# A change to a kernel

A Trainium2 kernel in raw Bass. Each change is traced through the code before it is run; then its result is given, and at the end why.

## The inputs

From the reference program:

~~~python
kernel_name = 'mk_adj_ffn_d2_adj_r2_2ae07b'
~~~

The reference program's inputs, by name, type and shape:

~~~text
x: float32 [10000, 128]
adj: float32 [10000, 10000]
L0_gnn_item_feat: float32 [10000, 128]
L0_gnn_W_item: float32 [128, 128]
L0_gnn_b_item: float32 [128]
L0_gnn_W_user: float32 [128, 128]
L0_gnn_b_user: float32 [128]
L0_ffn_W_ih: float32 [512, 128]
L0_ffn_W_hh: float32 [512, 128]
L0_ffn_b_ih: float32 [512]
L0_ffn_b_hh: float32 [512]
L0_ffn_W_lin: float32 [2, 128]
L0_ffn_b_lin: float32 [2]
L0_ffn_fw_att: float32 [1, 128]
L0_ffn_bw_att: float32 [1, 128]
L1_gnn_W: float32 [128, 128]
L1_ffn_W_fx: float32 [512, 128]
L1_ffn_b_fx: float32 [512]
L1_ffn_W_x: float32 [512, 128]
L1_ffn_b_x: float32 [512]
L1_ffn_W_slice: float32 [64, 64]
L1_ffn_b_slice: float32 [64]
L1_ffn_temperature: float32 [1, 8, 1, 1]
L1_ffn_hy_in_w: float32 [1168, 512]
L1_ffn_hy_conv_w: float32 [640, 3]
L1_ffn_hy_conv_b: float32 [640]
L1_ffn_hy_dt_bias: float32 [8]
L1_ffn_hy_A_log: float32 [8]
L1_ffn_hy_D: float32 [8]
L1_ffn_hy_fcD_w: float32 [8, 512]
L1_ffn_hy_norm_w: float32 [512]
L1_ffn_hy_out_w: float32 [512, 512]
L1_ffn_out_w: float32 [128, 512]
L1_ffn_out_b: float32 [128]
~~~

## The kernel

This version passes the check below. Parts that the changes do not touch are left out, as marked.

~~~python
from contextlib import ExitStack
import numpy as np
import concourse.bass as bass
from concourse import mybir
F32 = mybir.dt.float32
I32 = mybir.dt.int32
ALU = mybir.AluOpType
ACT = mybir.ActivationFunctionType
AXX = mybir.AxisListType.X
N, D = 10000, 128
T = 125
TILES = N // T
# ... lines 13 to 17 left out
DE = D + 1
# ... lines 19 to 25 left out
def chain(engine, sem, start=0):
    count = [start]
    def link(instruction):
        count[0] = count[0] + 1
        instruction.then_inc(sem, 1)
        engine.wait_ge(sem, count[0])
    return link
# ... lines 33 to 38 left out
def setup(nc, m, W_item, b_item, W_user, b_user, W_ih, W_hh, b_ih, b_hh, gnn_w, x, item):
    with ExitStack() as c:
        sem = lambda n: c.enter_context(nc.semaphore(n))
# ... lines 42 to 53 left out
        bank = m["bank"]
# ... lines 55 to 59 left out
        def _(sp):
# ... lines 61 to 77 left out
            with sp.Fori(0, GROUPS // 2 - 1) as i:
                for k in range(2):
                    sp.wait_ge(item_turned, i * 2 + (k + 1))
                    sp.dma_start(item_in[k][:], item_view[:, bass.ds((i * 2 + 2 + k) * GROUP, GROUP), :]
# ... lines 82 to 91 left out
        def _(pe):
# ... lines 93 to 100 left out
            with pe.Fori(0, GROUPS // 2) as i:
                for k in range(2):
# ... lines 103 to 109 left out
                    nc.tensor.matmul(bank[2 + k][0:T, 0:GD], m["ones_row"][0:1, 0:T],
                                     brow[0:1].rearrange("a q d -> a (q d)"),
                                     start=True, stop=False, skip_group_check=True)
                    for q in range(GROUP):
                        t = nc.tensor.matmul(bank[2 + k][0:T, q * D:(q + 1) * D], item_t[k][:, q * T:(q + 1) * T],
                                             m["w_item"][:], start=False, stop=(q == GROUP - 1),
                                             skip_group_check=True)
# ... lines 117 to 124 left out
        def _(dve):
# ... lines 126 to 132 left out
            nc.vector.tensor_copy(m["w_ih"][:, 0:256], bank[0][:, 256:512])
            nc.vector.tensor_copy(m["w_ih"][:, 256:512], bank[1][:, 0:256])
            nc.vector.tensor_copy(m["w_hh"][:, 0:256], bank[1][:, 256:512]).then_inc(w_kept, 1)
            nc.vector.memset(m["note"][0:1, 0:1], 0.0).then_inc(item_kept, 1)
            nc.vector.tensor_copy(m["w_hh"][:, 256:512], bank[2][:, 0:256]).then_inc(w_kept, 1)
# ... lines 138 to 141 left out
            with dve.Fori(0, GROUPS // 2) as i:
                for k in range(2):
                    dve.wait_ge(item_done, i * 2 + (k + 1))
                    nc.vector.tensor_copy(items[:, bass.ds((i * 2 + k) * GROUP, GROUP), 0:D],
                                          bank[2 + k][0:T, 0:GD].rearrange("p (q d) -> p q d", d=D)
                                          ).then_inc(item_kept, 1)
def norm_stats(nc, m, tag):
    with ExitStack() as c:
        sem = lambda n: c.enter_context(nc.semaphore(n + tag))
        sb = lambda n, s: c.enter_context(nc.sbuf_tensor(n + tag, s, F32))
        stats_done, var_done, root_done, step = sem("stats_done"), sem("var_done"), sem("root_done"), sem("nstep")
# ... lines 153 to 156 left out
        def _(dve):
            with dve.Fori(0, GROUPS) as g:
                for q in range(GROUP):
                    nc.vector.bn_stats(parts[:, bass.ds(g * GROUP + q, 1), :], m["stream"][:, bass.ds(g * GROUP + q, 1), :]
                                       ).then_inc(stats_done, 1)
            dve.wait_ge(stats_done, TILES)
            link = chain(dve, step)
# ... lines 164 to 176 left out
def norm_transposed(nc, m, tag):
    with ExitStack() as c:
        sem = lambda n: c.enter_context(nc.semaphore(n + tag))
        rows_ready, turned, kept = sem("rows_ready"), sem("turned"), sem("kept")
        rows = [c.enter_context(nc.sbuf_tensor(f"rows{k}{tag}", [T, GROUP, D], F32)) for k in range(2)]
        bank = m["bank"]
        block = c.enter_context(nc.Block())
        def normalise(dve, g, k):
            for q in range(GROUP):
                i = nc.vector.tensor_scalar(rows[k][:, q, :], m["stream"][:, bass.ds(g * GROUP + q, 1), :],
                                            m["mean"][:, bass.ds(g * GROUP + q, 1)],
                                            m["rstd"][:, bass.ds(g * GROUP + q, 1)], ALU.subtract, ALU.mult)
# ... lines 189 to 211 left out
        def _(act):
            with act.Fori(0, GROUPS // 2) as i:
                for k in range(2):
                    act.wait_ge(turned, i * 2 + (k + 1))
                    nc.scalar.activation(m["wide2"][:, bass.ds((i * 2 + k) * GT, GT)], bank[k][:, 0:GT],
                                         ACT.Copy).then_inc(kept, 1)
def adjacency_pass(nc, m, adj, first):
    tag = "_a" if first else "_b"
    cols = DE if first else D
    with ExitStack() as c:
        sem = lambda n: c.enter_context(nc.semaphore(n + tag))
# ... lines 223 to 232 left out
        bank = m["bank"]
        sums = [bank[4], bank[5]]
# ... lines 235 to 238 left out
        def _(sp):
            def load(g, turn, s):
                sp.dma_start(panel[s][:], rows[:, bass.ds(g * GROUP, GROUP), bass.ds(turn * (SLOTS * PCOLS) + s * PCOLS, PCOLS)]
# ... lines 242 to 262 left out
        def _(pe):
# ... lines 264 to 275 left out
            with pe.Fori(0, GROUPS) as g:
# ... lines 277 to 279 left out
                for h in range(2):
                    nc.tensor.matmul(sums[h][0:T, 0:2 * DE], m["ones_row"][0:1, 0:T],
                                     m["open_row" if first else "zero_row"][0:1].rearrange("a q d -> a (q d)"),
                                     start=True, stop=False, skip_group_check=True)
                if first:
                    for q in range(GROUP):
                        t = nc.tensor.matmul(sums[q // 2][0:T, q % 2 * DE:q % 2 * DE + D], user[:, q * T:(q + 1) * T],
                                             m["w_user"][:], start=False, stop=False, skip_group_check=True)
                    t.then_inc(user_read, 1)
                with pe.Fori(0, TURNS) as turn:
                    for b in range(BODY):
                        if (b + AHEAD) % PB == 0:
                            s = (b + AHEAD) // PB
                            panel_ready(s % SLOTS, g * TURNS + turn + (2 if s == SLOTS else 1))
                        t = transposes(b + AHEAD)
                        pe.wait_ge(staged[b % 2], g * (TILES // 2) + turn * (BODY // 2) + (b // 2 + 1))
                        for q in range(GROUP):
                            t = nc.tensor.matmul(sums[q // 2][0:T, q % 2 * DE:q % 2 * DE + cols],
                                                 stage[b % STAGES][:, q * T:(q + 1) * T],
                                                 feats[:, bass.ds(turn * BODY + b, 1), 0:cols],
                                                 start=False, stop=False, skip_group_check=True)
                        if (b + AHEAD) % PB == PB - 1:
                            t.then_inc(panel_read, 1)
                for h in range(2):
                    t = nc.tensor.matmul(sums[h][0:T, 0:2 * DE], m["ones_row"][0:1, 0:T],
                                         m["zero_row"][0:1].rearrange("a q d -> a (q d)"),
                                         start=False, stop=True, skip_group_check=True)
                t.then_inc(sums_done, 1)
        def evacuate(engine, which):
            def copy(n, b):
                engine.wait_ge(turned, n + 1)
                src, dst = bank[b % STAGES][0:T, 0:GT], stage[b % STAGES][:]
                if which == 0:
                    nc.vector.tensor_copy(dst, src).then_inc(staged[0], 1)
                else:
                    nc.scalar.activation(dst, src, ACT.Copy).then_inc(staged[1], 1)
            return copy
        @block.vector
        def _(dve):
            copy = evacuate(dve, 0)
            nc.vector.memset(fresh[:], 0.0).then_inc(sums_read, 1)
            with dve.Fori(0, GROUPS) as g:
                with dve.Fori(0, TURNS) as turn:
                    for b in range(0, BODY, 2):
                        copy(g * TILES + turn * BODY + b, b)
                dve.wait_ge(sums_done, g + 1)
                dve.wait_ge(added, g + 1)
                for h in range(2):
                    two = sums[h][0:T, 0:2 * DE].rearrange("p (q d) -> p q d", d=DE)
                    if first:
                        nc.vector.tensor_scalar(fresh[:, 2 * h:2 * h + 2, :], two[:, :, 0:D], 0.0, None, ALU.max)
                        i = nc.vector.tensor_copy(m["degree"][:, bass.ds(g * GROUP + 2 * h, 2)], two[:, :, D])
                    else:
                        for q in range(2):
                            i = nc.vector.tensor_scalar(fresh[:, 2 * h + q, :], two[:, q, 0:D],
                                                        m["dinv"][:, bass.ds(g * GROUP + 2 * h + q, 1)],
                                                        0.0, ALU.mult, ALU.max)
                i.then_inc(sums_read, 1)
        @block.scalar
        def _(act):
            copy = evacuate(act, 1)
            with act.Fori(0, GROUPS) as g:
                with act.Fori(0, TURNS) as turn:
                    for b in range(1, BODY, 2):
                        copy(g * TILES + turn * BODY + b, b)
        @block.gpsimd
        def _(pool):
            def add(g):
                pool.wait_ge(sums_read, g + 2)
                here = m["stream"][:, bass.ds(g * GROUP, GROUP), :]
                nc.gpsimd.tensor_tensor(here, here, fresh[:], ALU.add).then_inc(added, 1)
            if first:
                nc.gpsimd.tensor_copy(user[:], m["wide2"][:, 0:GT]).then_inc(user_staged, 1)
            nc.gpsimd.memset(m["note"][:], 0.0).then_inc(added, 1)
            with pool.Fori(1, GROUPS) as g:
                if first:
                    pool.wait_ge(user_read, g)
                    nc.gpsimd.tensor_copy(user[:], m["wide2"][:, bass.ds(g * GT, GT)]).then_inc(user_staged, 1)
                add(g - 1)
            add(GROUPS - 1)
def common(nc, c):
    sb = lambda n, s: c.enter_context(nc.sbuf_tensor(n, s, F32))
    return {
        "bank": [c.enter_context(nc.psum_tensor(f"bank{k}", [128, 512], F32)) for k in range(8)],
        "ident": sb("ident", [128, 128]),
        "stream": sb("stream", [T, TILES, D]),
        "wide1": sb("wide1", [128, TILES * DE]),
        "wide2": sb("wide2", [128, N]),
        "mean": sb("mean", [T, TILES]), "rstd": sb("rstd", [T, TILES]),
        "degree": sb("degree", [T, TILES]), "dinv": sb("dinv", [T, TILES]),
        "w_item": sb("w_item", [D, D]), "w_user": sb("w_user", [D, D]), "gnn_w": sb("gnn_w", [D, D]),
        "w_ih": sb("w_ih", [D, 512]), "w_hh": sb("w_hh", [D, 512]), "gate_b": sb("gate_b", [D, 4]),
# ... lines 372 to 380 stand in the diff
    with ExitStack() as c:
        sem = lambda n: c.enter_context(nc.semaphore(n + "_l"))
        sb = lambda n, s, d=F32: c.enter_context(nc.sbuf_tensor(n + "_l", s, d))
        ready, sweep_open, scaled = sem("ready"), sem("sweep_open"), sem("scaled")
        gates_summed = [sem(f"gates_summed{k}") for k in range(2)]
        gates_read = [sem(f"gates_read{k}") for k in range(2)]
        gates_done = [sem(f"gates_done{k}") for k in range(2)]
        parts_done = [sem(f"parts_done{k}") for k in range(2)]
        cell_done = [sem(f"cell_done{k}") for k in range(2)]
        tanh_done = [sem(f"tanh_done{k}") for k in range(2)]
        u_done = [sem(f"u_done{k}") for k in range(2)]
        marked, counted, flag_set = sem("marked"), sem("counted"), sem("flag_set")
        W = [hi - lo for lo, hi in LANES]
        pre = [sb(f"pre{k}", [D, 4, W[k]]) for k in range(2)]
        gate = [sb(f"gate{k}", [D, 4, W[k]]) for k in range(2)]
        keep = [sb(f"keep{k}", [D, W[k]]) for k in range(2)]
        put = [sb(f"put{k}", [D, W[k]]) for k in range(2)]
        tc = [sb(f"tc{k}", [D, W[k]]) for k in range(2)]
        cell = sb("cell", [D, CHUNKS])
# ... lines 400 to 407 stand in the diff
        I, F, G, O = range(4)
        block = c.enter_context(nc.Block())
# ... lines 410 to 442 stand in the diff
                act.wait_ge(cell_done[k], n + 1)
                nc.scalar.activation(tc[k][:], cell[:, lo:hi], ACT.Tanh, scale=0.5).then_inc(tanh_done[k], 1)
            def sweep(s):
                gates(0, s * STEPS)
                squash(0, s * STEPS)
                gates(1, s * STEPS)
                with act.Fori(1, STEPS) as t:
                    squash(1, s * STEPS + t - 1)
                    gates(0, s * STEPS + t)
                    squash(0, s * STEPS + t)
                    gates(1, s * STEPS + t)
# ... lines 454 to 463 stand in the diff
            link = chain(dve, ready)
            for w, gain in ((m["w_ih"], 0.5), (m["w_hh"], 0.25)):
                nc.vector.tensor_scalar(w[:, 0:2 * D], w[:, 0:2 * D], gain, None, ALU.mult)
                nc.vector.tensor_scalar(w[:, 3 * D:4 * D], w[:, 3 * D:4 * D], gain, None, ALU.mult)
            nc.vector.tensor_scalar(m["w_hh"][:, 2 * D:3 * D], m["w_hh"][:, 2 * D:3 * D], 0.5, None, ALU.mult)
            nc.vector.tensor_scalar(m["gate_b"][:, 0:2], m["gate_b"][:, 0:2], 0.5, None, ALU.mult)
            nc.vector.tensor_scalar(m["gate_b"][:, 3:4], m["gate_b"][:, 3:4], 0.5, None, ALU.mult)
            nc.vector.memset(u_before[:, :, 0], 0.0)
# ... lines 472 to 482 stand in the diff
                lo, hi = LANES[k]
                dve.wait_ge(gates_done[k], n + 1)
                nc.vector.scalar_tensor_tensor(put[k][:], gate[k][:, I, :], 1.0, gate[k][:, G, :], ALU.add, ALU.mult)
                nc.vector.scalar_tensor_tensor(keep[k][:], gate[k][:, F, :], 1.0, cell[:, lo:hi], ALU.add, ALU.mult
                                               ).then_inc(parts_done[k], 1)
                dve.wait_ge(parts_done[k], n + 1)
                nc.vector.scalar_tensor_tensor(cell[:, lo:hi], keep[k][:], 0.5, put[k][:], ALU.mult, ALU.add
                                               ).then_inc(cell_done[k], 1)
            def emit(k, n, t):
                lo, hi = LANES[k]
                dve.wait_ge(tanh_done[k], n + 1)
                nc.vector.scalar_tensor_tensor(u_now[:, lo:hi, t] if isinstance(t, int) else u_now[:, lo:hi, bass.ds(t, 1)],
                                               gate[k][:, O, :], 1.0, tc[k][:], ALU.add, ALU.mult).then_inc(u_done[k], 1)
            def sweep(s):
                nc.vector.tensor_copy(cell[:], cell_start[:]).then_inc(sweep_open, 1)
                dve.wait_ge(sweep_open, s + 1)
# ... lines 499 to 516 stand in the diff
                dve.wait_ge(u_done[1], n + s + 2)
                step = [0]
                def after(i):
                    step[0] = step[0] + 1
                    i.then_inc(scaled, 1)
                    dve.wait_ge(scaled, s * 8 + step[0])
                last = CHUNKS - 1
                after(nc.vector.tensor_tensor(near[:, 0, :], u_before[:, 1:CHUNKS, 0], u_start[:, 1:CHUNKS], ALU.subtract))
                after(nc.vector.tensor_tensor(near[:, 1, :], cell[:, 0:last], cell_start[:, 1:CHUNKS], ALU.subtract))
                after(nc.vector.tensor_tensor(near[:], near[:], near[:], ALU.mult))
                after(nc.vector.tensor_copy(u_start[:, 1:CHUNKS], u_before[:, 1:CHUNKS, 0]))
                after(nc.vector.tensor_copy(cell_start[:, 1:CHUNKS], cell[:, 0:last]))
                nc.vector.tensor_scalar(near[:], near[:], TOLERANCE * TOLERANCE, None, ALU.is_le).then_inc(marked, 1)
                dve.wait_ge(counted, s + 1)
# ... lines 531 to 543 stand in the diff
        sem = lambda n: c.enter_context(nc.semaphore(n + "_m"))
        sb = lambda n, s: c.enter_context(nc.sbuf_tensor(n + "_m", s, F32))
        loaded, prepared, thr_made, step = sem("loaded"), sem("prepared"), sem("thr_made"), sem("step")
        logits, gated, scanned, summed = sem("logits"), sem("gated"), sem("scanned"), sem("summed")
        shifted, turned, added, total_known = sem("shifted"), sem("turned"), sem("added"), sem("total_known")
        w_lin, fw, bw, b_row = sb("w_lin", [D, 2]), sb("fw", [D, 1]), sb("bw", [D, 1]), sb("b_row", [1, 2])
        w_diff, thr = sb("w_diff", [D, 128]), sb("thr", [D, 1])
        k_inc, k_own, k_total = sb("k_inc", [D, 1]), sb("k_own", [D, 1]), sb("k_total", [D, 1])
        ones = sb("ones", [D, GT])
        own = [sb(f"own{k}", [D, GT]) for k in range(2)]
        inc = [sb(f"inc{k}", [D, GT]) for k in range(2)]
        part = [sb(f"part{k}", [D, GT]) for k in range(2)]
        moved = [sb(f"moved{k}", [D, GT]) for k in range(2)]
        bank = m["bank"]
        u = m["wide1"][:, 1:N + 1]
        block = c.enter_context(nc.Block())
        @block.sync
        def _(sp):
            sp.dma_start(w_lin[:], W_lin.rearrange("l d -> d l"), allow_slow_non_contiguous=True).then_inc(loaded, 16)
            sp.dma_start(fw[:], fw_att.rearrange("a d -> d a"), allow_slow_non_contiguous=True).then_inc(loaded, 16)
            sp.dma_start(bw[:], bw_att.rearrange("a d -> d a"), allow_slow_non_contiguous=True).then_inc(loaded, 16)
            sp.dma_start(b_row[:], b_lin.rearrange("(a l) -> a l", a=1)).then_inc(loaded, 16)
        @block.tensor
        def _(pe):
            pe.wait_ge(prepared, 2)
            nc.tensor.matmul(bank[2][:, 0:1], m["ones_row"][0:1, :], b_row[0:1, 0:1],
                             start=True, stop=True).then_inc(thr_made, 1)
            with pe.Fori(0, GROUPS // 2) as i:
                for k in range(2):
                    pe.wait_ge(gated, i * 2 + (k + 1))
                    nc.tensor.matmul(bank[k][:, 0:GT], w_diff[:], u[:, bass.ds((i * 2 + k) * GT, GT)],
                                     start=True, stop=True).then_inc(logits, 1)
            with pe.Fori(0, GROUPS // 2) as i:
                for k in range(2):
                    pe.wait_ge(shifted, i * 2 + (k + 1))
                    pe.wait_ge(added, i * 2 + (k + 1))
                    for q in range(GROUP):
                        t = nc.tensor.transpose(bank[3 + k][0:T, q * D:(q + 1) * D], moved[k][:, q * T:(q + 1) * T],
                                                m["ident"][:])
                    t.then_inc(turned, 1)
        @block.vector
        def _(dve):
            link = chain(dve, step)
            dve.wait_ge(loaded, 64)
            link(nc.vector.memset(ones[:], 1.0))
            link(nc.vector.tensor_tensor(w_lin[:, 0:1], w_lin[:, 1:2], w_lin[:, 0:1], ALU.subtract))
            nc.vector.tensor_scalar(w_diff[:], ones[:, 0:128], w_lin[:, 0:1], None, ALU.mult).then_inc(prepared, 1)
            link(nc.vector.tensor_tensor(b_row[0:1, 0:1], b_row[0:1, 0:1], b_row[0:1, 1:2], ALU.subtract))
            nc.vector.tensor_scalar(b_row[0:1, 0:1], b_row[0:1, 0:1], 2.0, None, ALU.mult).then_inc(prepared, 1)
            link(nc.vector.tensor_tensor(k_inc[:], fw[:], bw[:], ALU.subtract))
            nc.vector.tensor_scalar(k_inc[:], k_inc[:], 0.5, None, ALU.mult)
            nc.vector.tensor_scalar(k_own[:], fw[:], -0.5, None, ALU.mult)
            nc.vector.tensor_scalar(k_total[:], bw[:], 0.5, None, ALU.mult)
            nc.vector.memset(inc[1][:], 0.0)
            dve.wait_ge(thr_made, 1)
            link(nc.vector.tensor_copy(thr[:], bank[2][:, 0:1]))
            dve.sem_inc(gated, 2)
            dve.sem_inc(added, 2)
            with dve.Fori(0, GROUPS // 2) as i:
                for k in range(2):
                    n = i * 2 + k
                    here = u[:, bass.ds(n * GT, GT)]
                    dve.wait_ge(logits, n + 1)
                    nc.vector.scalar_tensor_tensor(own[k][:], bank[k][:, 0:GT], thr[:], here, ALU.is_gt, ALU.mult
                                                   ).then_inc(gated, 1)
                    dve.wait_ge(gated, n + 3)
                    nc.vector.tensor_tensor_scan(inc[k][:], ones[:], own[k][:], inc[1 - k][:, GT - 1:GT], ALU.mult, ALU.add
                                                 ).then_inc(scanned, 1)
                    dve.wait_ge(scanned, n + 1)
                    nc.vector.scalar_tensor_tensor(part[k][:], inc[k][:], k_inc[:], here, ALU.mult, ALU.add
                                                   ).then_inc(summed, 1)
                    dve.wait_ge(summed, 2 * n + 1)
                    nc.vector.scalar_tensor_tensor(here, own[k][:], k_own[:], part[k][:], ALU.mult, ALU.add
                                                   ).then_inc(summed, 1)
            nc.vector.tensor_tensor(k_total[:], k_total[:], inc[1][:, GT - 1:GT], ALU.mult).then_inc(total_known, 1)
            with dve.Fori(0, GROUPS // 2) as i:
                for k in range(2):
                    n = i * 2 + k
                    dve.wait_ge(turned, n + 1)
                    here = m["stream"][:, bass.ds(n * GROUP, GROUP), :]
# ... lines 624 to 626 left out
        def _(act):
            act.wait_ge(total_known, 1)
            with act.Fori(0, GROUPS // 2) as i:
                for k in range(2):
                    n = i * 2 + k
                    act.wait_ge(added, n + 1)
                    nc.scalar.activation(moved[k][:], u[:, bass.ds(n * GT, GT)], ACT.Identity, bias=k_total[:]
                                         ).then_inc(shifted, 1)
def graph_features(nc, m):
    with ExitStack() as c:
        sem = lambda n: c.enter_context(nc.semaphore(n + "_f"))
        sb = lambda n, s: c.enter_context(nc.sbuf_tensor(n + "_f", s, F32))
        rooted, step, rows_ready, turned, kept, made, stored = (
            sem("rooted"), sem("step"), sem("rows_ready"), sem("turned"), sem("kept"), sem("made"), sem("stored"))
# ... lines 641 to 643 left out
        bank = m["bank"]
# ... lines 645 to 647 left out
        def _(dve):
            link = chain(dve, step)
            dve.wait_ge(rooted, 1)
            inverse_root(nc, link, m["dinv"][:], root[:], m["degree"][:], spare[:])
            def normalise(g, k):
                for q in range(GROUP):
                    i = nc.vector.tensor_scalar(rows[k][:, q, :], m["stream"][:, bass.ds(g * GROUP + q, 1), :],
                                                m["mean"][:, bass.ds(g * GROUP + q, 1)],
                                                m["rstd"][:, bass.ds(g * GROUP + q, 1)], ALU.subtract, ALU.mult)
                i.then_inc(rows_ready, 1)
            def store(g, k):
                dve.wait_ge(made, g + 1)
                scale = m["dinv"][:, bass.ds(g * GROUP, GROUP)].rearrange("p (q a) -> p q a", a=1).to_broadcast([T, GROUP, D])
                nc.vector.tensor_tensor(feats[:, bass.ds(g * GROUP, GROUP), 0:D],
# ... lines 662 to 672 left out
        def _(pe):
            def work(n, k, free):
# ... lines 675 to 681 left out
                for q in range(GROUP):
                    t = nc.tensor.matmul(bank[2 + k][0:T, q * D:(q + 1) * D], norm_t[k][:, q * T:(q + 1) * T], m["gnn_w"][:],
                                         start=(q == 0), stop=(q == GROUP - 1), skip_group_check=True)
# ... lines 685 to 697 left out
HEADS, HP, SL = 8, 64, 64
HID = HEADS * HP
HS = HEADS * SL
KC = HID // 128
def slice_weights(nc, m, W_fx, b_fx, W_x, b_x, W_slice, b_slice, temperature, fcD_w, hy_in_w, hy_out_w, out_w):
    with ExitStack() as c:
        sem = lambda n: c.enter_context(nc.semaphore(n + "_w"))
        sb = lambda n, s: c.enter_context(nc.sbuf_tensor(n + "_w", s, F32))
        loaded, turned, kept, step, temp_ready, temp_made, products = (
            sem("loaded"), sem("turned"), sem("kept"), sem("step"), sem("temp_ready"), sem("temp_made"), sem("products"))
# ... lines 708 to 712 left out
        bank = m["bank"]
# ... lines 714 to 743 left out
        def _(pe):
            pe.wait_ge(loaded, 16 * (loads + HEADS))
            for n, (dst, src, r, cc) in enumerate(turns):
# ... lines 747 to 752 left out
            for h in range(HEADS):
                nc.tensor.matmul(bank[5][:, h * SL:(h + 1) * SL], x_raw[:, h, :], m["s_t"][:],
                                 start=(h == 0), stop=(h == HEADS - 1), skip_group_check=True)
            for h in range(HEADS):
                i = nc.tensor.matmul(bank[6][0:1, h * SL:(h + 1) * SL], bx[:, h:h + 1], m["s_t"][:],
                                     start=(h == 0), stop=(h == HEADS - 1), skip_group_check=True)
            i.then_inc(products, 1)
        @block.vector
        def _(dve):
            for n, (dst, src, r, cc) in enumerate(turns):
                dve.wait_ge(turned, n + 1)
                nc.vector.tensor_copy(dst, bank[n % 4][0:cc, 0:r]).then_inc(kept, 1)
            link = chain(dve, step)
# ... lines 766 to 775 left out
def slice_tokens(nc, m, scratch):
    with ExitStack() as c:
        sem = lambda n: c.enter_context(nc.semaphore(n + "_s"))
# ... lines 779 to 791 left out
        bank = m["bank"]
# ... lines 793 to 810 left out
        def _(dve):
            for k in range(2):
                nc.vector.memset(rows[k][:, :, D:DE], 1.0)
            def normalise(g, k):
                wait_from(dve, w_turned, (g - 1) * GROUP)
                for q in range(GROUP):
                    i = nc.vector.tensor_scalar(rows[k][:, q, 0:D], m["stream"][:, bass.ds(g * GROUP + q, 1), :],
                                                m["mean"][:, bass.ds(g * GROUP + q, 1)],
                                                m["rstd"][:, bass.ds(g * GROUP + q, 1)], ALU.subtract, ALU.mult)
# ... lines 820 to 828 left out
            def tile(n, k, q, nothing_before):
                b = q % 2
                sums = bank[2 + b][0:T, :].rearrange("p (h g) -> p h g", g=SL)
                dve.wait_ge(logits, n + 1)
                nc.vector.tensor_reduce(peak[b][:], sums, AXX, ALU.max).then_inc(maxed, 1)
                dve.wait_ge(maxed, n + 1)
                nc.vector.tensor_tensor(less[b][:], sums, wide(peak[b]), ALU.subtract).then_inc(lessened, 1)
# ... lines 836 to 872 left out
        def _(sp):
            with sp.Fori(0, GROUPS) as g:
                for q in range(GROUP):
                    b = q % 2
                    sp.wait_ge(w_kept, g * GROUP + (q + 1))
                    sp.dma_start(scratch[bass.ds(g * GROUP + q, 1)].rearrange("a p c -> p (a c)"),
# ... lines 879 to 882 left out
        def _(pe):
            zeros = m["zero_row"][0:1].rearrange("a q d -> a (q d)")
            for h in range(2):
                nc.tensor.matmul(bank[6 + h][:, 0:2 * DE], m["ones_row"][0:1, :], zeros, start=True, stop=False,
                                 skip_group_check=True)
# ... lines 888 to 892 left out
            def apply(n, k, q):
# ... lines 894 to 896 left out
                for r in range(KC):
                    nc.tensor.matmul(bank[6 + r // 2][:, r % 2 * DE:(r % 2 + 1) * DE], flat[:, r * 128:(r + 1) * 128],
                                     rows[k][:, q, :], start=False, stop=False, skip_group_check=True)
# ... lines 900 to 925 left out
            for h in range(2):
                nc.tensor.matmul(bank[6 + h][:, 0:2 * DE], m["ones_row"][0:1, :], zeros, start=False, stop=True,
                                 skip_group_check=True)
def mixer(nc, m, hy_conv_w, hy_conv_b, hy_dt_bias, hy_A_log, hy_D, hy_norm_w):
    with ExitStack() as c:
        sem = lambda n: c.enter_context(nc.semaphore(n + "_x"))
        sb = lambda n, s: c.enter_context(nc.sbuf_tensor(n + "_x", s, F32))
        loaded, pe_done, dve_done, act_done, step, dt_step = (
            sem("loaded"), sem("pe_done"), sem("dve_done"), sem("act_done"), sem("step"), sem("dt_step"))
# ... lines 935 to 937 left out
        sums, sums_t, n_row, n_col = sb("sums", [128, KC, DE]), sb("sums_t", [D, HS]), sb("n_row", [1, HS]), sb("n_col", [S, HEADS])
# ... lines 939 to 952 left out
        bank = m["bank"]
# ... lines 954 to 969 left out
        def _(pe):
            mm, turn = nc.tensor.matmul, nc.tensor.transpose
            loose = dict(skip_group_check=True)
            pe.wait_ge(dve_done, 1)
            for k in range(KC):
                i = turn(bank[0][:, k * 128:(k + 1) * 128], sums[:, k, 0:D], ident[:])
            for k in range(KC):
                i = mm(bank[1][0:1, k * 128:(k + 1) * 128], sums[:, k, D:DE], ident[:], start=(k == 0), stop=True, **loose)
# ... lines 978 to 1061 left out
        def _(dve):
            v = nc.vector
            link = chain(dve, step)
            wide = lambda t: t.rearrange("p (h a) -> p h a", a=1).to_broadcast([S, HEADS, HP])
            v.tensor_copy(sums[:, 0:2, :], bank[6][:, 0:2 * DE].rearrange("p (q d) -> p q d", d=DE))
            v.tensor_copy(sums[:, 2:4, :], bank[7][:, 0:2 * DE].rearrange("p (q d) -> p q d", d=DE)).then_inc(dve_done, 1)
# ... lines 1068 to 1098 left out
            dve.sem_inc(dve_done, 1)
# ... lines 1100 to 1130 left out
            dve.sem_inc(dve_done, 1)
# ... lines 1132 to 1149 left out
            dve.sem_inc(dve_done, 1)
# ... lines 1151 to 1160 left out
def gather_out(nc, m, scratch, out_b, out):
    with ExitStack() as c:
        sem = lambda n: c.enter_context(nc.semaphore(n + "_o"))
# ... lines 1164 to 1168 left out
        bank = m["bank"]
# ... lines 1170 to 1172 left out
        def _(sp):
            for q in range(GROUP):
                sp.dma_start(b_row[0:1, q, :], out_b.rearrange("(a d) -> a d", a=1)).then_inc(row_loaded, 16)
            def load(g, k):
                sp.dma_start(weight[k][:], scratch[bass.ds(g * GROUP, GROUP)].rearrange("t p c -> p t c")).then_inc(w_loaded[k], 16)
# ... lines 1178 to 1184 left out
        def _(pe):
            pe.wait_ge(row_loaded, 16 * GROUP)
            def work(g, i, k, free):
# ... lines 1188 to 1190 left out
                nc.tensor.matmul(bank[k][0:T, 0:GD], m["ones_row"][0:1, 0:T], b_row[0:1].rearrange("a q d -> a (q d)"),
                                 start=True, stop=False, skip_group_check=True)
                for q in range(GROUP):
                    for r in range(KC):
                        t = nc.tensor.matmul(bank[k][0:T, q * D:(q + 1) * D], weight[k][:, q, r * T:(r + 1) * T],
                                             m["proj"][:, r, :], start=False, stop=(r == KC - 1), skip_group_check=True)
# ... lines 1197 to 1203 left out
        def _(dve):
            with dve.Fori(0, GROUPS // 2) as i:
                for k in range(2):
                    g = i * 2 + k
                    dve.wait_ge(products, g + 1)
                    here = m["stream"][:, bass.ds(g * GROUP, GROUP), :]
# ... lines 1210 to 1212 left out
        def _(act):
            with act.Fori(0, GROUPS) as g:
                act.wait_ge(added, g + 1)
                act.dma_start(out_view[:, bass.ds(g * GROUP, GROUP), :], m["stream"][:, bass.ds(g * GROUP, GROUP), :]
# ... lines 1217 to 1254 left out
def kernel(**inputs):
# ... lines 1256 to 1259 left out
    for name in NAMES:
        a = np.ascontiguousarray(inputs[name])
# ... lines 1262 to 1268 left out
~~~

## The check

Each version is built for the chip and then run in the instruction-level simulator with its race detector on. The run must end, and the outputs must be finite and agree with the reference within bounds. A version can fail by a data race, a semaphore race, a deadlock, NaN or inf, wrong values, a read of memory that it has not written, or a refusal by the build. The simulator fills memory that was never written with NaN and refuses most reads of bytes that still belong to an earlier tile.

## Change 1, to the kernel above

~~~diff
--- before.py
+++ after.py
@@ -372,9 +372,9 @@
         "ones_row": sb("ones_row", [1, 128]), "zero_row": sb("zero_row", [1, 2, DE]),
         "open_row": sb("open_row", [1, 2, DE]), "note": sb("note", [1, 2]),
     }
-CHUNKS = 125
+CHUNKS = 200
 STEPS = N // CHUNKS
-LANES = [(0, 63), (63, CHUNKS)]
+LANES = [(0, CHUNKS // 2), (CHUNKS // 2, CHUNKS)]
 TOLERANCE = 1e-6
 SURE = 2
 def lstm(nc, m):
@@ -400,8 +400,8 @@
         cell_start, u_start = sb("cell_start", [D, CHUNKS]), sb("u_start", [D, CHUNKS])
         near = sb("near", [D, 2, CHUNKS - 1])
         ones_col, total, flag = sb("ones_col", [D, 1]), sb("total", [1, 1]), sb("flag", [1, 1], I32)
-        sums = [m["bank"][0], m["bank"][1]]
-        tally = m["bank"][2]
+        sums = [[m["bank"][0], m["bank"][1]], [m["bank"][2], m["bank"][3]]]
+        tally = m["bank"][4]
         inputs = m["wide2"][:].rearrange("p (c l) -> p c l", l=STEPS)
         u_before = m["wide1"][:, 0:N].rearrange("p (c l) -> p c l", l=STEPS)
         u_now = m["wide1"][:, 1:N + 1].rearrange("p (c l) -> p c l", l=STEPS)
@@ -410,33 +410,39 @@
         @block.tensor
         def _(pe):
             def sweep(s):
-                with pe.Fori(0, STEPS) as t:
-                    for k, (lo, hi) in enumerate(LANES):
-                        bank = sums[k][:, 0:4 * W[k]].rearrange("p (g c) -> p g c", g=4)
-                        pe.wait_ge(gates_read[k], s * STEPS + t + 1)
-                        for g in range(4):
-                            nc.tensor.matmul(bank[:, g, :], m["w_ih"][:, g * D:(g + 1) * D], inputs[:, lo:hi, bass.ds(t, 1)],
-                                             start=(g == 0), stop=False, skip_group_check=True)
-                        pe.wait_ge(u_done[k], s * (STEPS + 1) + t + 1)
-                        for g in range(4):
-                            i = nc.tensor.matmul(bank[:, g, :], m["w_hh"][:, g * D:(g + 1) * D],
-                                                 u_before[:, lo:hi, bass.ds(t, 1)],
-                                                 start=False, stop=(g == 3), skip_group_check=True)
-                        i.then_inc(gates_summed[k], 1)
+                with pe.Fori(0, STEPS // 2) as pair:
+                    for odd in range(2):
+                        t = pair * 2 + odd
+                        for k, (lo, hi) in enumerate(LANES):
+                            bank = sums[k][odd][:, 0:4 * W[k]].rearrange("p (g c) -> p g c", g=4)
+                            for g in range(4):
+                                nc.tensor.matmul(bank[:, g, :], m["w_ih"][:, g * D:(g + 1) * D],
+                                                 inputs[:, lo:hi, bass.ds(t, 1)],
+                                                 start=(g == 0), stop=False, skip_group_check=True)
+                            pe.wait_ge(u_done[k], s * (STEPS + 1) + t + 1)
+                            for g in range(4):
+                                i = nc.tensor.matmul(bank[:, g, :], m["w_hh"][:, g * D:(g + 1) * D],
+                                                     u_before[:, lo:hi, bass.ds(t, 1)],
+                                                     start=False, stop=(g == 3), skip_group_check=True)
+                            i.then_inc(gates_summed[k], 1)
                 pe.wait_ge(marked, s + 1)
                 nc.tensor.matmul(tally[0:1, 0:2 * (CHUNKS - 1)], ones_col[:], near[:].rearrange("p a c -> p (a c)"),
                                  start=True, stop=True).then_inc(counted, 1)
             with pe.Fori(0, SURE) as s:
                 sweep(s)
-            pe.wait_ge(flag_set, SURE)
+            pe.wait_ge(flag_set, 1)
             unsettled = pe.value_load(flag[0:1, 0:1])
             with pe.If(unsettled > 0):
-                with pe.Fori(SURE, CHUNKS) as s:
+                sweep(SURE)
+            pe.wait_ge(flag_set, 2)
+            still_unsettled = pe.value_load(flag[0:1, 0:1])
+            with pe.If(still_unsettled > 0):
+                with pe.Fori(SURE + 1, CHUNKS) as s:
                     sweep(s)
         @block.scalar
         def _(act):
             def gates(k, n):
-                act.wait_ge(gates_read[k], n + 2)
+                act.wait_ge(gates_read[k], n + 1)
                 nc.scalar.activation(gate[k][:], pre[k][:], ACT.Tanh).then_inc(gates_done[k], 1)
             def squash(k, n):
                 lo, hi = LANES[k]
@@ -454,10 +460,14 @@
                 squash(1, s * STEPS + (STEPS - 1))
             with act.Fori(0, SURE) as s:
                 sweep(s)
-            act.wait_ge(flag_set, SURE)
+            act.wait_ge(flag_set, 1)
             unsettled = act.value_load(flag[0:1, 0:1])
             with act.If(unsettled > 0):
-                with act.Fori(SURE, CHUNKS) as s:
+                sweep(SURE)
+            act.wait_ge(flag_set, 2)
+            still_unsettled = act.value_load(flag[0:1, 0:1])
+            with act.If(still_unsettled > 0):
+                with act.Fori(SURE + 1, CHUNKS) as s:
                     sweep(s)
         @block.vector
         def _(dve):
@@ -472,11 +482,9 @@
             nc.vector.memset(cell_start[:], 0.0)
             nc.vector.memset(u_start[:], 0.0)
             link(nc.vector.memset(ones_col[:], 1.0))
-            dve.sem_inc(gates_read[0], 1)
-            dve.sem_inc(gates_read[1], 1)
-            def take(k, n):
+            def take(k, n, odd):
                 dve.wait_ge(gates_summed[k], n + 1)
-                bank = sums[k][:, 0:4 * W[k]].rearrange("p (g c) -> p g c", g=4)
+                bank = sums[k][odd][:, 0:4 * W[k]].rearrange("p (g c) -> p g c", g=4)
                 bias = m["gate_b"][:].rearrange("p (g a) -> p g a", a=1).to_broadcast([D, 4, W[k]])
                 nc.vector.tensor_tensor(pre[k][:], bank, bias, ALU.add).then_inc(gates_read[k], 1)
             def update(k, n):
@@ -499,18 +507,22 @@
                 dve.sem_inc(u_done[0], 1)
                 dve.sem_inc(u_done[1], 1)
                 n = s * STEPS
-                take(0, n)
+                take(0, n, 0)
                 update(0, n)
-                take(1, n)
+                take(1, n, 0)
                 emit(0, n, 0)
-                with dve.Fori(1, STEPS) as t:
+                def step_of(t, odd):
                     n = s * STEPS + t
                     update(1, n - 1)
-                    take(0, n)
+                    take(0, n, odd)
                     emit(1, n - 1, t - 1)
                     update(0, n)
-                    take(1, n)
+                    take(1, n, odd)
                     emit(0, n, t)
+                with dve.Fori(0, STEPS // 2 - 1) as pair:
+                    step_of(pair * 2 + 1, 1)
+                    step_of(pair * 2 + 2, 0)
+                step_of(STEPS - 1, 1)
                 n = s * STEPS + (STEPS - 1)
                 update(1, n)
                 emit(1, n, STEPS - 1)
@@ -531,13 +543,16 @@
                 after(nc.vector.tensor_reduce(total[:], tally[0:1, 0:2 * last], AXX, ALU.add))
                 after(nc.vector.tensor_scalar(total[:], total[:], -1.0, float(2 * last * D), ALU.mult, ALU.add))
                 after(nc.vector.tensor_copy(flag[:], total[:]))
-                dve.sem_inc(flag_set, 1)
             with dve.Fori(0, SURE) as s:
                 sweep(s)
-            dve.wait_ge(flag_set, SURE)
+            dve.sem_inc(flag_set, 1)
             unsettled = dve.value_load(flag[0:1, 0:1])
             with dve.If(unsettled > 0):
-                with dve.Fori(SURE, CHUNKS) as s:
+                sweep(SURE)
+            dve.sem_inc(flag_set, 1)
+            still_unsettled = dve.value_load(flag[0:1, 0:1])
+            with dve.If(still_unsettled > 0):
+                with dve.Fori(SURE + 1, CHUNKS) as s:
                     sweep(s)
 def mix(nc, m, W_lin, b_lin, fw_att, bw_att):
     with ExitStack() as c:
~~~

### Trace

**Step 1, hunks in order.**
- Constants: CHUNKS 125→200, so STEPS 80→50. LANES become (0,100) and (100,200), and W=[100,100].
- PSUM names: `sums` becomes two banks per lane, [0,1] and [2,3]. `tally` moves from bank 2 to bank 4.
- `pe` sweep: steps run in pairs, the bank is picked by `odd`, and `pe.wait_ge(gates_read[k], ...)` is removed. The tail becomes two tests of `flag`, on `flag_set` 1 and 2.
- `act`: the `gates` wait changes from n+2 to n+1, and the tail has the same two tests.
- `dve` setup: the two `dve.sem_inc(gates_read[...], 1)` lines are removed, and `take` gets `odd`.
- `dve` sweep: a pair loop with `step_of`, and a last step on its own.
- `dve` tail: `sem_inc(flag_set, 1)` moves out of the sweep, and `dve.wait_ge(flag_set, SURE)` is removed.

**Step 2, shapes and space.** A lane view is 4*100=400 fp32, or 1600 B, inside one 2048 B bank. The tally is 2*199=398 fp32, or 1592 B, also inside one bank. SBUF grows by 1200 B each for the `pre` and `gate` pairs, 300 B each for the `keep`, `put` and `tc` pairs, `cell`, `cell_start` and `u_start`, and 600 B for `near`. That is 4800 B. The three big common buffers take 40960+41280+40000 B, so this growth is small. The 3-D views use l=50, and 200*50=10000 fits `wide2` and both `wide1` windows.

**Step 3, does the DVE visit the same steps and banks as PE?** PE runs pair 0..24, t=0..49, with odd=t%2. DVE runs `take(0, n, 0)` and `take(1, n, 0)` for t=0. Its loop has pair 0..23: the first trip gives t=1 (odd 1) and t=2 (odd 0), a middle trip with pair 11 gives t=23 and 24, and the last gives t=47 and 48. Then `step_of(STEPS - 1, 1)` takes t=49 from the odd bank. The parities agree on all fifty steps. In `emit`, t is an integer at 0, 48 and 49 and an expression elsewhere; both branches exist.

**Step 4, can PE overwrite a bank before `take` has read it?** At step t PE writes `sums[k][t%2]`, last read by `take(k, t-2)`. Before that, in step t-1, PE passed `u_done[k] >= s*51 + t`. The sweep opening brings the count to s*51+1, and emit j brings it to s*51+j+2, so the wait needs emit t-2. That emit waits for tanh, which waits for cell, which waits for `gates_done`, which ACT raises after `gates_read` of `take(k, t-2)`. The reuse inside a sweep is ordered. For t=0 and t=1 of the next sweep, PE has passed `pe.wait_ge(marked, s + 1)`, raised after all takes of the sweep. This part of the removed wait is replaced.

**Step 5, ACT's new threshold.** With no opening increment, `take(k, n)` raises `gates_read[k]` to n+1, and `act.wait_ge(gates_read[k], n + 1)` is that take. `gate[k]` cannot be rewritten under `emit(k, n)`, since the next take needs `gates_summed[k]` at n+2, which inside a sweep needs that emit's `u_done`. Thresholds and increments match.

**Step 6, what else did the removed PE wait protect?** In the old code the first PE instruction of the phase waited for `gates_read[k] >= 1`. That first unit came from `dve.sem_inc(gates_read[0], 1)` and its twin for lane 1. They stood after `link(nc.vector.memset(ones_col[:], 1.0))`, which is after

`nc.vector.tensor_scalar(w[:, 0:2 * D], w[:, 0:2 * D], gain, None, ALU.mult)`

for w = `m["w_ih"]`, and after the matching write of columns 3D:4D. So the unit also told PE that the input weights had been halved.

In the new code PE's first instruction, at s=0, pair=0, odd=0, k=0, g=0, is

`nc.tensor.matmul(bank[:, g, :], m["w_ih"][:, g * D:(g + 1) * D], inputs[:, lo:hi, bass.ds(t, 1)], ...)`

and nothing precedes it in `def _(pe)`: the diff prints that function from its head, with `sweep` followed by `with pe.Fori(0, SURE) as s`. The first wait is `pe.wait_ge(u_done[k], s * (STEPS + 1) + t + 1)`, after the four input matmuls.

Could another wait order them? `ready` is used by DVE's own chain only. The block's opening comes before both engines' streams and cannot order a DVE write inside the block with a PE read inside it. The Trainium skill's architecture page states that engines run in parallel and meet only through semaphores. So g=0, 1 and 3 of lane 0, step 0 read columns 0:128, 128:256 and 384:512 of `w_ih` while DVE rewrites those same bytes in place. Nothing orders the read with the write: a data race on SBUF, on every schedule.

**Step 7, are the other operands affected?** `w_hh` and `u_before` are read after the `u_done` wait, whose first increment DVE issues at the sweep opening, after the chained `ones_col` memset. `gate_b` is read by DVE itself. `near` and `ones_col` follow `marked`. Lane 1's first matmuls stand after PE's lane 0 `u_done` wait, so only lane 0's first four matmuls are exposed, and of them g=2 reads columns that are not scaled in `w_ih`.

**Step 8, the flag.** The last `after` waits for `scaled` at s*8+8 (five calls plus three), so `flag` is written before `dve.sem_inc(flag_set, 1)` and before DVE's own `value_load`; the removed DVE wait is not missed. In `sweep(SURE)` the flag is rewritten only after PE raised `counted` and ACT raised `tanh_done` in that sweep, both after their first loads. If `unsettled` is 0, the second load sees the same 0 and all three engines skip. Counts for s=2, then s=3 onward, continue without a gap.

**Step 9, weighing.** Bank reuse, thresholds and branching hold. The removed opening increment also carried the order "scaled `w_ih` before PE reads it", and no remaining wait carries it. The values could differ too, since the first step may use unscaled gate weights, but the race detector should meet the unordered access first. The forecast is a data race between DVE's scaling of `w_ih` and PE's first input matmuls.

Verdict before the run: it fails with a data race (chance of passing: 4 in 100).

### Result

The version failed with a data race.

~~~text
RaceCondition: Single-core race (core 0)
READ(w_ih) without proper synchronization with prior op WRITE(w_ih) which is DVE instruction #1259, but this READ is only synchronized with DVE instructions through #1258.
Prior Instruction I-2129 : DVE TensorScalarPtr out=[dt.float32@w_ih_set:[[512, 128], [1, 256]]] in=[dt.float32@w_ih_set:[[512, 128], [1, 256]], 0.5] op0=AluOpType.mult reverse0=False op1=AluOpType.bypass reverse1=False apply_transpose=False is_tensor_scalar_addr=False is_scalar_tensor_tensor=False is_tensor_tensor_scan=False negate_second_output=False 
Current Instruction I-1735 :  PE Matmult out=[dt.float32@bank0_set:[[512, 128], [1, 100]]] in=[dt.float32@wide2_set:R[PE_tmp_1733][[10000, 128], [50, 100]], dt.float32@w_ih_set:[[512, 128], [1, 128]]] start_tensor_calc=True stop_tensor_calc=False tile_size=(128, 128) tile_position=(0, 0) 
~~~

## Trying a fix

Step 6 found this fault: the write, DVE instruction #1259, halves columns 0:256 of `w_ih`; the PE read I-1735 takes columns 0:128 into bank0, ordered only through #1258. PE needs one wait before its first sweep; `ready` reaches 1 after the chained `ones_col` memset.

~~~diff
--- before.py
+++ after.py
@@ -429,4 +429,5 @@
                 nc.tensor.matmul(tally[0:1, 0:2 * (CHUNKS - 1)], ones_col[:], near[:].rearrange("p a c -> p (a c)"),
                                  start=True, stop=True).then_inc(counted, 1)
+            pe.wait_ge(ready, 1)
             with pe.Fori(0, SURE) as s:
                 sweep(s)
~~~

The `ones_col` memset stands after both in-place scalings on DVE and raises `ready`, so its completion puts them before all PE reads. The printed setup has one link, hence the count 1 is reached without PE and cannot deadlock. Bank reuse and both flag tests remain as traced in steps 4 and 8. The remaining risk is a hidden fault in the new branches or the values with 200 chunks; it looks small. Chance of passing: 90 in 100.

The patched version passed the check.

The pass confirms that PE's missing wait on `ready` was the fault and that nothing else stops this run; the run was not on a chip. The patch cures the fault and keeps both banks. It gives up any overlap of lane 0's first input matmuls with the rest of the DVE setup, which the kernel before the change did not have either. A semaphore on the last `w_ih` scaling could release PE before the later `w_hh` and `gate_b` scalings.

## Why change 1 failed

The rule comes from the architecture page of the Trainium skill: engines run in parallel, and only a semaphore orders a PE read after a DVE write. Before the change the opening unit of `gates_read` told PE both that the bank was free and that the weights were scaled; the second bank replaces only the first service. A chip could meet the fault too: the matmul may load unscaled or partly scaled weights (not run).

The trace in hindsight. The forecast was right, for the right cause. Step 6 decided it: it named what the removed opening increment also carried, and the pair of instructions that the message reports. Steps 6 and 7, on which the verdict rests, hold. One remark of step 3 is loose: in `emit`, t is an integer at 0 for lane 0 only, at 48 for lane 1 only and at 49 for both lanes; lane 1 at 0 and lane 0 at 48 are emitted inside the pair loop with an expression. Nothing follows from it, since both branches exist.

Recounted: `u_done` reaches s*51+j+2 after emit j, `scaled` takes eight steps a sweep, the tally has 398 columns, SBUF grows by 4800 B, and DVE takes steps 1 to 48 in 24 pairs, then 49.

Bank reuse, the n+1 threshold and the flag branches stand unchanged in the patched version, so those closures of steps 3, 4, 5 and 8 agree with its pass. The possible wrong values of step 9 come from the same missing order, which the patched version restores; no run shows them.

To carry over. When a wait is removed, as double buffering may allow, list everything its increments came after, including one-time in-place preparation of operands, and check that each consumer instruction that touches those bytes is still ordered behind the write.
